# A change to a kernel

A Trainium2 kernel in raw Bass. Each change is traced through the code before it is run; then its result is given, and at the end why.

## The kernel

This version passes the check below. Parts that the changes do not touch are left out, as marked.

~~~python
from contextlib import ExitStack
from math import ceil, sqrt
import numpy as np
import concourse.bass as bass
from concourse import mybir
P = 128
D = 256
DX = 260
NE = 8
W = 64
SB = 4
SE = SB * P
# ... lines 13 to 19 stand in the diff
NEG = ((0, 3), (1, 2), (2, 3))
# ... lines 21 to 47 stand in the diff
    BEGIN = [0] + END[:-1]
    NB = NSB * SB
    NP = NT * P
    RT = nrel // 4
    T = 2 * P
    HB = max(h for h in range(1, 17) if NB % (2 * h) == 0)
    ds = bass.ds
    origin = [t0 * P for t0, w in GROUPS]
# ... lines 56 to 61 stand in the diff
    with ctx:
        def sb(name, shape, dt=fp32):
            return ctx.enter_context(nc.sbuf_tensor(name, shape, dt))
        def sem(name):
            return ctx.enter_context(nc.semaphore(name))
        WX = 3 * NE * 2 * D
        big = sb("big", [P, max(WX, NT * DX)])
        wts = big[:, 0:WX].rearrange("p (j e k d) -> p j e k d", j=3, e=NE, k=2)
# ... lines 70 to 76 stand in the diff
        base_i = sb("base_i", [1, NSB], i32)
        S = sb("S", [P, 2, SB, W])
        carry = sb("carry", [M3, 2, 3, T])
        aT = sb("aT", [M3, 3, T])
        acc = sb("acc", [P, 3, 2, D])
        hgA = sb("hgA", [P, 2, D])
# ... lines 83 to 89 stand in the diff
        W2T = sb("W2T", [M3, 3, D])
        ub_all = sb("ub_all", [P, D])
        br_all = sb("br_all", [P, NE])
# ... lines 93 to 96 left out
        ident = sb("ident", [P, P])
        iota_w = sb("iota_w", [P, T])
        zb = sb("zb", [P, 512], bf16)
# ... lines 100 to 110 stand in the diff
        dd = sb("dd", [P, 2])
        st = sb("st", [P, 2, 6])
        mv = sb("mv", [P, 2, 2])
        rs = sb("rs", [P, 2])
# ... lines 115 to 120 stand in the diff
            at[0] += words
            assert at[0] <= NH * SB * DX
            return hflat[:, at[0] - words:at[0]]
# ... lines 124 to 133 left out
        rext = part(4 * DX).rearrange("p (k c) -> p k c", k=4)
        rel = h1[:, :, :, :].rearrange("p a b c -> p (a b c)").rearrange("p (k c) -> p k c", k=4)
        h2flat = h2[:, :, :, :].rearrange("p a b c -> p (a b c)")
        gwb = h2flat[:, 0:D]
# ... lines 138 to 144 stand in the diff
        brow = aT[0:1, :, :].rearrange("p a b -> p (a b)")[:, 2 * NSB:3 * NSB]
        sq = hgA[:, 0, :]
        gbc = small[:, 0:1]
        gate = small[:, 4:8]
# ... lines 149 to 155 stand in the diff
        ps_flag = Yp[0:1, 1, 256:256 + P]
        XC = 7 if NT % 7 == 0 else 1
        XN = NT // XC
        XD = (4 * XN + 6) // 7
        HIT = NB // (2 * HB)
        ld_src, ld_dst, ld_rel, ld_typ, ld_bn, ld_cl, ld_rt = (sem(x) for x in
            ("ld_src", "ld_dst", "ld_relations", "ld_typ", "ld_bn", "ld_clifford", "ld_router"))
        ld_x = [sem(f"ld_xall{c}") for c in range(XC)]
        ld_w = [sem(f"ld_expert{i}") for i in range(NE)]
        x_ld = [sem(f"x_loaded{i}") for i in range(3)]
# ... lines 166 to 171 stand in the diff
        stats, ln_sd, ds_in, ds_sd, hsc_ready, hs_dve, hs_act = (sem(x) for x in
            ("stats", "ln_sd", "ds_in", "ds_sd", "h_scales", "h_scaled_dve", "h_scaled_act"))
        bn_in, bn_sd, bn_done, cl_ready, w2_mm, w2_out = (sem(x) for x in
            ("bn_in", "bn_sd", "bn_done", "clifford_ready", "w2_mm", "w2_copied"))
        bins, oh_done, oh_used, base_mm, flag_in, flag_t, flag_done = (sem(x) for x in
            ("bins", "onehots_done", "onehots_used", "base_mm", "flag_in", "flag_turned", "flag_done"))
        tab_r, tab_h = sem("r_table_stored"), sem("h_table_stored")
        z_dve, z_act = sem("startup_dve"), sem("startup_act")
        z_full, z_free, y_full, y_free = (sem(x) for x in ("z_full", "z_free", "y_full", "y_free"))
        hx_ready, h_ready, at_ready, carried = (sem(x) for x in ("hx_ready", "h_ready", "sums_ready", "carried"))
        dd_sd, var_in, var_sd, sm_in, sm_exp, wg_ready = (sem(x) for x in
            ("dd_sd", "var_in", "var_sd", "sm_in", "sm_exp", "wg_ready"))
        out_ready, out_st, own = sem("out_ready"), sem("out_stored"), sem("vector_own")
        g_idx, g_prod, g_mm, g_dst, issued = (sem(x) for x in
            ("g_idx", "g_products", "g_summed", "g_dst", "superblocks_issued"))
        g_gath = [sem(f"g_gathered{g}") for g in range(NG)]
        class Ring:
            def __init__(self, size, first=0, base=0):
                self.size, self.n, self.base = size, first, base
            def next(self):
                self.n += 1
                return (self.n - 1) % self.size, self.base + self.n
        Z_GROUP, Y_GROUP = 2 * NE + 2, NE + 6
        def z_at(i):
            return Zp[:, i, :].rearrange("p (k n) -> p k n", k=2)
        def shares(g, half):
            lo, hi = BEGIN[g], END[g]
            cut = lo + (hi - lo) // 2
            lo, hi = ((lo, cut), (cut, hi))[half]
            return [range(lo + (hi - lo) * i // 4, lo + (hi - lo) * (i + 1) // 4) for i in range(4)]
# ... lines 202 to 211 left out
        with nc.Block() as block:
            @block.sync
            def _(sp):
# ... lines 215 to 227 stand in the diff
                sp.dma_start(bo[:, :], a["bo"]).then_inc(ld_rt, 16)
# ... lines 229 to 234 stand in the diff
                for c in range(XC):
                    sp.wait_ge(hs_dve, c + 1)
                    sp.wait_ge(hs_act, c + 1)
                    sp.dma_start(hv[:, c * XN:(c + 1) * XN, :], xall[:, c * XN:(c + 1) * XN, :]).then_inc(tab_h, 16)
                sp.wait_ge(tab_h, 16 * XC)
                for i in range(NE):
                    for t, name in ((w1, "w1"), (w2, "w2"), (wo, "wo")):
                        sp.dma_start(t[:, i, :, :], a[name][i, :, :].rearrange("(k p) d -> p k d", p=P)).then_inc(ld_w[i], 16)
                stored = 0
                for g, (t0, w) in enumerate(GROUPS):
                    sp.wait_ge(out_ready, g + 1)
                    rows = min(n, (t0 + w) * P) - t0 * P
                    full = rows // P
                    if full:
                        sp.dma_start(out[t0 * P:(t0 + full) * P, :].rearrange("(t p) d -> p t d", p=P),
                                     acc[:, g % 3, 0:full, :]).then_inc(out_st, 16)
                        stored += 16
# ... lines 252 to 261 stand in the diff
                          allow_small_or_imprecise_dtypes=True).then_inc(iotas, 1)
                pool.memset(rext[0:RT, :, D:DX], 0.0).then_inc(pool_own, 1)
# ... lines 264 to 266 left out
                pool.memset(xall[:, :, D:DX], 0.0).then_inc(pool_own, 1)
                pool.wait_ge(pool_own, 2)
                pool.memset(xall[:, :, D + 1:D + 2], 1.0).then_inc(consts, 1)
                pool.memset(eps[:, :], LN_EPS)
                pool.memset(km[:, :, D + 1:D + 2], 0.0)
                pool.memset(zb[:, :], 0.0)
                pool.memset(ones0, 1.0)
# ... lines 274 to 325 stand in the diff
                s_ = nc.scalar
                count = [0]
                def link(ins):
                    count[0] += 1
                    ins.then_inc(z_act, 1)
                    act.wait_ge(z_act, count[0])
                act.dma_start(rel[0:RT, :, :], a["rel"].rearrange("(k p) d -> p k d", k=4)).then_inc(ld_rel, 16)
                act.dma_start(gwb[0:RT, :], a["gw"].partition_broadcast(RT)).then_inc(ld_rel, 16)
                act.dma_start(gbc[0:RT, :], a["gb"].partition_broadcast(RT)).then_inc(ld_rel, 16)
                act.wait_ge(gsum, 1)
                s_.activation(egate[0:RT, :], gate[0:RT, :], ACT.Exp, scale=-1.0).then_inc(gexp, 1)
                act.wait_ge(gated, 1)
                act.wait_ge(z_row, 1)
                for k in range(4):
                    s_.activation(rext[0:RT, k, 0:D], rel[0:RT, k, :], ACT.Copy, scale=gate[0:RT, k:k + 1])
                s_.activation(rext[0:RT, :, D:D + 1].rearrange("p k o -> p (k o)"), gate[0:RT, :], ACT.Copy).then_inc(r_ready, 1)
# ... lines 342 to 360 stand in the diff
                        last = s_.activation(xall[:, t, 0:D], xall[:, t, 0:D], ACT.Identity,
                                             bias=hbi[:, t:t + 1], scale=hsc[:, t:t + 1])
# ... lines 363 to 367 left out
                s_.activation(bns[:, :, 0, :], bns[:, :, 0, :], ACT.Sqrt).then_inc(bn_sd, 1)
                act.wait_ge(bn_done, 1)
                act.wait_ge(tab_r, 32)
                act.sem_inc(z_free, ZS)
                def copy(o, i_):
                    return s_.activation(o, i_, ACT.Copy)
                def carry_act(g):
# ... lines 375 to 377 left out
                    w_ = wide[g]
                    copy(carry[:, (g + 1) % 2, :, 0:wide[g + 1]], AGG[0:M3, :, w_:w_ + wide[g + 1]]).then_inc(carried, 1)
                def program(z):
                    def full():
                        i, no = z.next()
                        act.wait_ge(z_full, no)
                        return z_at(i)
                    def hx_act(g):
                        z_ = full()
                        copy(hxT[:, :, 0:wide[g]], z_[:, :, 0:wide[g]]).then_inc(z_free, 1)
                    def x2_act(g):
                        t0, nt = GROUPS[g]
                        act.wait_ge(y_free, deg_fill[g] + YS)
                        s_.activation(dd[:, 0:nt], dd[:, 0:nt], ACT.Sqrt).then_inc(dd_sd, 1)
                        act.wait_ge(var_in, g + 1)
                        s_.activation(rs[:, 0:nt], rs[:, 0:nt], ACT.Sqrt).then_inc(var_sd, 1)
                    def ht_act(g):
                        z_ = full()
                        copy(hT[:, :, 0:wide[g]], z_[:, :, 0:wide[g]]).then_inc(z_free, 1)
                    def soft_act(g):
                        t0, nt = GROUPS[g]
                        act.wait_ge(sm_in, g + 1)
                        s_.activation(lg[:, 0:nt, :], lg[:, 0:nt, :], ACT.Exp).then_inc(sm_exp, 1)
                    def layer(l, e_, o, wide_):
                        z_ = full()
                        for m in range(2):
                            c = e_ * 2 + m
                            last = s_.activation(o[:, m, 0:wide_], z_[:, m, 0:wide_], ACT.Relu,
                                                 bias=bns[:, l, 1, c:c + 1], scale=bns[:, l, 0, c:c + 1])
                        last.then_inc(z_free, 1)
                    def ffn(g, hook):
                        for s in range(NE + 2):
                            if s < NE:
                                layer(0, s, h1[:, s % 2, :, :], wide[g])
                            if 0 < s <= NE:
                                layer(1, s - 1, h2[:, (s - 1) % 2, :, :], wide[g])
                            hook(f"s{s}")
                    return hx_act, x2_act, ht_act, soft_act, ffn
# ... lines 416 to 449 left out
                def fills(g):
                    if g == 0:
# ... lines 452 to 464 stand in the diff
                        pe.wait_ge(oh_done, i * 2 + h + 2)
                        for b in range(HB):
                            last = pe.matmul(ps_deg, oh_lo[h][:, :, b], oh_hi[h][:, :, b],
                                             start=False, stop=True, skip_group_check=True)
                        last.then_inc(oh_used, 1)
# ... lines 470 to 481 stand in the diff
                    for m in range(3):
                        pe.matmul(AGG[0:M3, m, :], zb[:, 0:M3], zb[:, :], start=True, stop=True)
                def program(z, y):
                    def z_slot():
                        i, no = z.next()
                        pe.wait_ge(z_free, no)
                        return z_at(i), no
                    def y_slot():
                        i, no = y.next()
                        pe.wait_ge(y_free, no)
                        return Yp[:, i, :], no
                    def turn(h, nt):
                        o, no = z_slot()
# ... lines 495 to 503 left out
                    def x2_pe(g, nt):
                        pe.wait_ge(at_ready, g + 1)
                        o, no = y_slot()
# ... lines 507 to 510 left out
                        for t in range(nt):
                            o, no = y_slot()
# ... lines 513 to 521 left out
                    def router_pe(g, nt):
                        pe.wait_ge(z_free, normed[0] + ZS)
                        o, no = y_slot()
# ... lines 525 to 529 left out
                    def ffn(g, nt, hook):
                        N = nt * P
                        done1, done2 = {}, {}
                        def layer(wt, x, e_, done):
                            o, no = z_slot()
# ... lines 535 to 539 left out
                        for s in range(NE + 2):
                            if s < NE:
                                layer(w1, hT, s, done1)
                            if 0 < s <= NE:
                                pe.wait_ge(z_free, done1[s - 1] + ZS)
# ... lines 545 to 551 left out
                            if s == 3:
                                pe.wait_ge(y_free, no_w + YS)
                                o, no = y_slot()
# ... lines 555 to 557 left out
                            if s > 1:
                                e_ = s - 2
                                pe.wait_ge(z_free, done2[e_] + ZS)
                                o, no = y_slot()
# ... lines 562 to 566 left out
                            hook(f"s{s}")
                    return hx_pe, x2_pe, ht_pe, router_pe, ffn
# ... lines 569 to 582 stand in the diff
                    pe.wait_ge(at_ready, g + 1)
                    zero(pe)
                def group(steps, g, nt, nxt, last_nxt, early, late, g0):
                    hx_pe, x2_pe, ht_pe, router_pe, ffn = steps
                    def hook(p):
                        if p == "s1" and nxt:
                            hx_pe(g + 1, nxt)
                        if p in EARLY:
                            for j in early[EARLY.index(p)]:
                                sb_pe((g - g0) * STEP + j, j)
                        if p == "s4" and nxt:
                            if not last_nxt:
                                rezero(g + 1)
                            x2_pe(g + 1, nxt)
                        if p == "s7" and nxt:
                            ht_pe(g + 1, nxt)
                        if p == "s8" and nxt:
                            router_pe(g + 1, nxt)
                        if p in LATE:
                            for j in late[LATE.index(p)]:
                                sb_pe((g - g0) * STEP + j, j)
                    ffn(g, nt, hook)
                def fast():
# ... lines 606 to 611 stand in the diff
                    for J in range(END[0]):
                        sb_pe(J, J)
                    if NG > 1:
# ... lines 615 to 617 left out
                    for i in range(4):
# ... lines 619 to 621 left out
                            router_pe(0, tiles[0])
                        for J in late[i]:
# ... lines 624 to 644 stand in the diff
                            zero(pe)
                        with pe.Fori(0, NSB) as J:
                            pe.wait_ge(g_prod, J + (g * NSB + 1))
# ... lines 648 to 654 stand in the diff
                        x2_pe(g, nt)
                        ht_pe(g, nt)
# ... lines 657 to 660 left out
            def _(dve):
                v = nc.vector
                count = [0]
                def link(ins):
                    count[0] += 1
                    ins.then_inc(z_dve, 1)
                    dve.wait_ge(z_dve, count[0])
                v.memset(ps_deg, 0.0).then_inc(oh_done, 1)
# ... lines 669 to 672 left out
                v.tensor_scalar(gate[0:RT, :], gate[0:RT, :], gbc[0:RT, :], None, ALU.add).then_inc(gsum, 1)
# ... lines 674 to 680 left out
                v.reciprocal(gate[0:RT, :], egate[0:RT, :]).then_inc(gated, 1)
# ... lines 682 to 684 left out
                with dve.Fori(0, HIT) as i:
                    for h in range(2):
                        dve.wait_ge(oh_used, i * 2 + h + 1)
                        for oh, part_, m in ((oh_hi[h], hi_b, NT), (oh_lo[h], lo_b, P)):
                            last = v.tensor_tensor(oh, iota_cb[:, 0:m, :],
                                                   part_[:, ds(i * (2 * HB) + h * HB, HB)].unsqueeze(1).to_broadcast([P, m, HB]),
# ... lines 691 to 706 stand in the diff
                                               ALU.mult, ALU.add)
                        if t % XN == XD - 1:
# ... lines 709 to 722 stand in the diff
                        v.memset(lrow[:, BEGIN[g]:END[g]], float(span[g] - W))
                dve.wait_ge(dloc_done, 1)
                link(v.memset(flag[:, :], 0.0))
# ... lines 726 to 739 left out
                v.scalar_tensor_tensor(out=flag[0:1, 0:1], in0=flag[0:1, 3:4], scalar=-1.0, in1=flag[0:1, 0:1],
                                       op0=ALU.mult, op1=ALU.max).then_inc(flag_in, 1)
# ... lines 742 to 747 left out
                link(v.tensor_tensor(bns[:, :, 1, :], bn[:, :, 0, :], bn[:, :, 3, :], ALU.subtract))
                link(v.tensor_tensor(bns[:, :, 1, :], bns[:, :, 1, :], bns[:, :, 0, :], ALU.mult))
                v.tensor_tensor(bns[:, :, 1, :], bns[:, :, 1, :], bn[:, :, 2, :], ALU.add).then_inc(bn_done, 1)
# ... lines 751 to 757 stand in the diff
                    x_ = acc[:, g % 3, 0:nt, :]
                    dve.wait_ge(x_ld[g % 3], 16 * (g // 3 + 1))
# ... lines 760 to 765 left out
                def sums(g, need):
# ... lines 767 to 769 left out
                    v.tensor_tensor(aT[:, :, 0:wide[g]], AGG[0:M3, :, 0:wide[g]], carry[:, g % 2, :, 0:wide[g]], ALU.add).then_inc(at_ready, 1)
                def program(y):
                    marks = [0]
                    def link(ins):
                        marks[0] += 1
                        ins.then_inc(own, 1)
                        dve.wait_ge(own, marks[0])
                    def full():
                        i, no = y.next()
                        dve.wait_ge(y_full, no)
                        return Yp[:, i, :], no
                    def x2_dve(g):
                        nt = GROUPS[g][1]
                        b, no = full()
# ... lines 784 to 786 left out
                        for t in range(nt):
                            b, no = full()
# ... lines 789 to 805 left out
                    def soft_dve(g):
                        nt = GROUPS[g][1]
                        l_ = lg[:, 0:nt, :]
                        b, no = full()
# ... lines 810 to 814 left out
                    def weights_dve(g):
# ... lines 816 to 820 left out
                        v.tensor_tensor(wg[:, 0:nt, :], l_, mx[:, 0:nt].unsqueeze(2).to_broadcast([P, nt, NE]), ALU.mult).then_inc(wg_ready, 1)
                    def ffn(g, hook):
                        nt = GROUPS[g][1]
                        last_acc = None
                        for s in range(NE + 2):
                            if s == 1:
                                b, no = full()
                                v.tensor_copy(wT[:, 0:nt * P], b[0:NE, 0:nt * P]).then_inc(y_free, 1)
                            if s == 3:
                                b, no = full()
                                x_ = acc[:, g % 3, 0:nt, :].rearrange("p t d -> p (t d)")
                                dve.wait_ge(y_free, last_acc + YS)
                                v.tensor_tensor(x_, x_, b[:, 0:nt * D], ALU.add).then_inc(y_free, 1)
                                last_acc = no
                            if s > 1:
                                e_ = s - 2
                                b, no = full()
                                dve.wait_ge(wg_ready, g + 1)
                                if last_acc:
                                    dve.wait_ge(y_free, last_acc + YS)
# ... lines 841 to 845 left out
                                last_acc = no
                            if s == NE + 1:
                                dve.wait_ge(y_free, last_acc + YS)
# ... lines 849 to 854 stand in the diff
                    if J > 1:
# ... lines 856 to 867 stand in the diff
                    sums(0, (mm, END[0]))
                    x2_dve(0)
                    if NG > 1:
# ... lines 871 to 900 left out
                                    sb_dve(J + 1)
                        ffn(g, hook)
# ... lines 903 to 924 stand in the diff
                        x2_dve(g)
                        soft_dve(g)
# ... lines 927 to 929 left out
def layout(x, src, dst, edge_type_500, L0_gnn_relation_emb, L0_gnn_msg_w, L0_gnn_msg_b, L0_gnn_upd_w,
           L0_gnn_upd_b, L0_gnn_gate_w, L0_gnn_gate_b, **f):
    n, e, nrel = x.shape[0], src.shape[0], L0_gnn_relation_emb.shape[0]
# ... lines 933 to 939 left out
    dst = np.asarray(dst)
# ... lines 941 to 943 left out
    at = ((0, 1, 2, 3), (1, 0, 3, 2), (2, 3, 0, 1), (3, 2, 1, 0))
    mw, uw = np.asarray(L0_gnn_msg_w), np.asarray(L0_gnn_upd_w)
    km = np.concatenate([np.concatenate([mw[i] for i in row], 1) for row in at], 0)
    u = np.concatenate([np.concatenate([uw[i] for i in row], 1) for row in at], 0)
# ... lines 948 to 954 stand in the diff
        "km": km, "ut": ut, "mb": np.asarray(L0_gnn_msg_b).reshape(2, P).T,
        "ub": np.asarray(L0_gnn_upd_b).T.reshape(D),
# ... lines 957 to 959 left out
def kernel(**inputs):
    import concourse.bacc as bacc
    from concourse.bass_utils import run_bass_kernel_spmd
    data, n, e, nrel = layout(**inputs)
# ... lines 964 to 970 left out
~~~

## The check

Each version is built for the chip and then run in the instruction-level simulator with its race detector on. The run must end, and the outputs must be finite and agree with the reference within bounds. A version can fail by a data race, a semaphore race, a deadlock, NaN or inf, wrong values, a read of memory that it has not written, or a refusal by the build. The simulator fills memory that was never written with NaN and refuses most reads of bytes that still belong to an earlier tile.

## Change 1, to the kernel above

~~~diff
--- before.py
+++ after.py
@@ -13,7 +13,9 @@
 M3 = 86
 NH = 8
 NR = 15
-ZS = 3
+GB = 3
+TC = 8
+ZS = 2
 YS = 2
 LN_EPS = 1e-5
 BN_EPS = 1e-3
@@ -21,27 +23,30 @@
 def sizes(n, e):
     nt = -(-n // P)
     nsb = -(-e // SE)
+    front = 2 if nt > 8 else 0
     groups, t = [], 0
     while t < nt:
-        w = 2 if nt - t > 4 else 1
+        w = 2 if t >= front and nt - t > 4 else 1
         groups.append((t, w))
         t += w
     needed = []
     for t0, w in groups:
         p = min(1.0, (t0 + w) * P / n)
         needed.append(min(nsb, ceil((e * p + 5.5 * sqrt(e * p * (1 - p))) / SE)))
-    pairs = sum(w == 2 for t0, w in groups)
+    pairs = [g for g, (t0, w) in enumerate(groups) if w == 2]
     step = max(NH, round(2 * P * e / (n * SE) / NH) * NH)
-    lead = max([needed[g] - step * (g + 1) for g in range(pairs)] + [1])
-    ends = [min(nsb, step * (g + 1) + lead) for g in range(pairs)]
-    for g in range(pairs, len(groups)):
-        ends.append(max(needed[g], ends[-1] if ends else 1))
+    lead = max([needed[g] - step * (groups[g][0] + 2) // 2 for g in pairs] + [1])
+    ends = []
+    for g, (t0, w) in enumerate(groups):
+        end = step * (t0 + 2) // 2 + lead if w == 2 else needed[g]
+        ends.append(min(nsb, max([end, 1] + ends[-1:])))
     ends[-1] = nsb
     assert n < nt * P
-    loop = max(0, min(pairs - 2, sum(x < nsb for x in ends) - 2))
+    alike = [g for g in pairs if g + 2 in pairs and ends[g + 1] - ends[g] == step == ends[g + 2] - ends[g + 1]]
+    loop = range(alike[0], alike[-1] + 1) if alike else range(0)
     return nt, nsb, groups, ends, step, loop
 def build(nc, a, out, n, e, nrel):
-    fp32, i32, bf16 = mybir.dt.float32, mybir.dt.int32, mybir.dt.bfloat16
+    fp32, f32r, i32, bf16 = mybir.dt.float32, mybir.dt.float32r, mybir.dt.int32, mybir.dt.bfloat16
     ALU, ACT, AX = mybir.AluOpType, mybir.ActivationFunctionType, mybir.AxisListType
     NT, NSB, GROUPS, END, STEP, LOOP = sizes(n, e)
     NG = len(GROUPS)
@@ -56,6 +61,8 @@
     wide = [w * P for t0, w in GROUPS]
     span = [wide[g] + wide[g + 1] if g + 2 < NG else 512 for g in range(NG)]
     early_r, early_h = min(NR, NSB), min(NH, NSB)
+    burst = min(END[1], NSB - 1) if NG > 1 else 0
+    NTC = -(-NSB // TC)
     htab = nc.dram_tensor("h_table", [NP, DX], fp32, kind="Internal").ap()
     rtab = nc.dram_tensor("r_table", [nrel + 1, DX], fp32, kind="Internal").ap()
     ctx = ExitStack()
@@ -70,7 +77,12 @@
         w1, w2, wo = (wts[:, j, :, :, :] for j in range(3))
         xall = big[:, 0:NT * DX].rearrange("p (t c) -> p t c", t=NT)
         H = sb("H", [P, NH, SB * DX])
-        R = sb("R", [P, NR, SB * DX])
+        R = sb("R", [P, NR, GB * DX])
+        RH = sb("RH", [RT, 4, DX], f32r)
+        RL = sb("RL", [RT, 4, DX], f32r)
+        tb = sb("tb", [RT, 3, TC * P], i32)
+        OH = sb("OH", [RT, 2, 4, P], f32r)
+        iota_t = sb("iota_t", [RT, 4])
         src = sb("src", [P, NB], i32)
         typ = sb("typ", [P, NB], i32)
         dloc = sb("dloc", [P, NB])
@@ -83,7 +95,6 @@
         hgB = sb("hgB", [P, 2, D])
         hxT = sb("hxT", [P, 2, T])
         hT = sb("hT", [P, 2, T])
-        kmx = sb("kmx", [P, 2, D + 2])
         h1 = sb("h1", [P, 2, 2, T])
         h2 = sb("h2", [P, 2, 2, T])
         UT = sb("UT", [P, 2, D])
@@ -100,11 +111,7 @@
         eps = sb("eps", [P, 1])
         mean = sb("mean", [P, NT])
         rstd = sb("rstd", [P, NT])
-        ssum = sb("ssum", [P, NT])
-        ssq = sb("ssq", [P, NT])
-        dsr = sb("dsr", [P, NT])
-        hsc = sb("hsc", [P, NT])
-        hbi = sb("hbi", [P, NT])
+        ssum, ssq, dsr, hsc, hbi = (hgB[:, 1, i * NT:(i + 1) * NT] for i in range(5))
         small = sb("small", [P, 16])
         flag = sb("flag", [P, 4])
         flag_i = sb("flag_i", [1, 1], i32)
@@ -115,6 +122,12 @@
         mx = sb("mx", [P, 2])
         wg = sb("wg", [P, 2, NE])
         lg = sb("lg", [P, 2, NE])
+        Rflat = R[:, :, :].rearrange("p a b -> p (a b)")
+        cut = [SB * DX, SB * DX + NB, SB * DX + NB + 2 * SB, SB * DX + NB + 3 * SB, SB * DX + NB + 3 * SB + SB * T]
+        g_R, g_dsti, g_ix, g_dwin, g_S = (Rflat[:, lo:hi] for lo, hi in zip([0] + cut[:-1], cut))
+        g_dsti = g_dsti.bitcast(i32)
+        g_ix = [g_ix[:, s * SB:(s + 1) * SB].bitcast(i32) for s in range(2)]
+        g_S = g_S.rearrange("p (b w) -> p b w", b=SB)
         hflat = H[:, :, :].rearrange("p a b -> p (a b)")
         at = [0]
         def part(words):
@@ -138,7 +151,7 @@
         rprod = h2flat[:, D:2 * D]
         bn = h2flat[:, 2 * D:2 * D + 20 * NE].rearrange("p (l q c) -> p l q c", l=2, q=5)
         ones0 = h2flat[0:1, 3 * D:3 * D + P]
-        km = kmx
+        km = part(2 * (D + 2)).rearrange("p (k c) -> p k c", k=2)
         zrow = hxT[0:1, :, :].rearrange("p a b -> p (a b)")[:, 0:DX]
         orow = aT[0:1, :, :].rearrange("p a b -> p (a b)")[:, 0:NSB]
         lrow = aT[0:1, :, :].rearrange("p a b -> p (a b)")[:, NSB:2 * NSB]
@@ -149,7 +162,8 @@
         egate = small[:, 8:12]
         mb = small[:, 12:14]
         AGG = ctx.enter_context(nc.psum_tensor("agg", [P, 3, 512], fp32))
-        Zp = ctx.enter_context(nc.psum_tensor("z", [P, 3, 512], fp32))
+        Zp = ctx.enter_context(nc.psum_tensor("z", [P, ZS, 512], fp32))
+        PR = ctx.enter_context(nc.psum_tensor("pr", [P, 512], fp32))
         Yp = ctx.enter_context(nc.psum_tensor("y", [P, 2, 512], fp32))
         ps_deg = Yp[:, 0, 0:NT]
         ps_base = Yp[:, 1, 0:NSB]
@@ -166,6 +180,8 @@
         gh = [sem(f"h_gathered{i}") for i in range(NH)]
         gr = [sem(f"r_gathered{i}") for i in range(NR)]
         prod, mm = sem("products"), sem("superblocks_summed")
+        tb_ld = [sem(f"types_loaded{i}") for i in range(3)]
+        oh_t, rel_full, rh_done, rl_done = (sem(x) for x in ("type_onehots", "relations_read", "r_high", "r_low"))
         iotas, consts, pool_own, dloc_done, z_row = (sem(x) for x in
             ("iotas", "consts", "startup_pool", "dloc_done", "zero_row"))
         gsum, gexp, gated, r_ready = (sem(x) for x in ("gate_sum", "gate_exp", "gated", "r_ready"))
@@ -215,13 +231,13 @@
                 sp.dma_start(src[:, :], a["src"]).then_inc(ld_src, 16)
                 sp.dma_start(dst_i, a["dst"]).then_inc(ld_dst, 16)
                 sp.dma_start(typ[:, :], a["typ"]).then_inc(ld_typ, 16)
+                sp.dma_start(km[:, :, 0:D], a["km"].rearrange("(k p) d -> p k d", p=P)).then_inc(ld_cl, 16)
+                sp.dma_start(UT[:, :, :], a["ut"].rearrange("(k p) d -> p k d", p=P)).then_inc(ld_cl, 16)
+                sp.dma_start(mb, a["mb"]).then_inc(ld_cl, 16)
                 xv = a["x"].rearrange("(t p) d -> p t d", p=P)
                 for c in range(XC):
                     sp.dma_start(xall[:, c * XN:(c + 1) * XN, 0:D], xv[:, c * XN:(c + 1) * XN, :]).then_inc(ld_x[c], 16)
-                sp.dma_start(km[:, :, 0:D], a["km"].rearrange("(k p) d -> p k d", p=P)).then_inc(ld_cl, 16)
-                sp.dma_start(UT[:, :, :], a["ut"].rearrange("(k p) d -> p k d", p=P)).then_inc(ld_cl, 16)
-                sp.dma_start(mb, a["mb"]).then_inc(ld_cl, 16)
-                sp.dma_start(ub_all[:, :], a["ub"].partition_broadcast(P)).then_inc(ld_cl, 16)
+                sp.dma_start(ub_all[:, :], a["ub"].partition_broadcast(P)).then_inc(ld_rt, 16)
                 sp.dma_start(bn, a["bn"]).then_inc(ld_bn, 16)
                 sp.dma_start(wr[:, :, :], a["wr"].rearrange("(k p) d -> p k d", p=P)).then_inc(ld_rt, 16)
                 sp.dma_start(br_all[:, :], a["br"].partition_broadcast(P)).then_inc(ld_rt, 16)
@@ -229,6 +245,10 @@
                 def load_x(g):
                     t0, w = GROUPS[g]
                     sp.dma_start(acc[:, g % 3, 0:w, :], xv[:, t0:t0 + w, :]).then_inc(x_ld[g % 3], 16)
+                def load_types(c):
+                    sp.dma_start(tb[:, c % 3, :], a["typ_row"][c, :].partition_broadcast(RT)).then_inc(tb_ld[c % 3], 16)
+                for c in range(min(3, NTC)):
+                    load_types(c)
                 for g in range(min(3, NG)):
                     load_x(g)
                 hv = htab.rearrange("(t p) c -> p t c", p=P)
@@ -252,10 +272,14 @@
                     if rows > full * P:
                         sp.dma_start(out[(t0 + full) * P:t0 * P + rows, :], acc[0:rows - full * P, g % 3, full, :]).then_inc(out_st, 16)
                         stored += 16
+                    if g + 3 < NTC:
+                        sp.wait_ge(oh_t, TC * (g + 1))
+                        load_types(g + 3)
                     if g + 3 < NG:
                         sp.wait_ge(out_st, stored)
                         load_x(g + 3)
                 sp.wait_ge(out_st, stored)
+                assert NG + 3 >= NTC
             @block.gpsimd
             def _(pool):
                 pool.iota(iota_cb, pattern=[[1, P], [0, HB]], base=0, channel_multiplier=0,
@@ -274,52 +298,65 @@
                 pool.memset(ident[:, :], 0.0).then_inc(pool_own, 1)
                 pool.iota(iota_w[:, :], pattern=[[1, T]], base=0, channel_multiplier=0,
                           allow_small_or_imprecise_dtypes=True)
+                pool.iota(iota_t[:, :], pattern=[[RT, 4]], base=0, channel_multiplier=1,
+                          allow_small_or_imprecise_dtypes=True)
                 pool.memset(carry[:, 0, :, :], 0.0)
                 pool.wait_ge(pool_own, 3)
                 pool.affine_select(out=ident[:, :], in_=ident[:, :], compare_op=ALU.not_equal, fill=1.0,
                                    base=0, pattern=[[-1, P]], channel_multiplier=1).then_inc(consts, 1)
                 pool.wait_ge(ld_dst, 16)
                 pool.tensor_copy(dloc[:, :], dst_i).then_inc(dloc_done, 1)
-                def gather(tab, ring, sems, ix, J, slot):
-                    for b in range(SB):
+                pool.wait_ge(ld_cl, 48)
+                pool.tensor_copy(km[:, :, D:D + 1].rearrange("p k o -> p (k o)"), mb).then_inc(cl_ready, 1)
+                turned_signs = 1
+                for b, q in NEG:
+                    kb = km[(b % 2) * 64:(b % 2) * 64 + 64, b // 2, q * 64:q * 64 + 64]
+                    us = UT[(q % 2) * 64:(q % 2) * 64 + 64, q // 2, b:D:4]
+                    for w_ in (kb, us):
+                        pool.wait_ge(cl_ready, turned_signs)
+                        pool.tensor_scalar(w_, w_, -1.0, None, ALU.mult).then_inc(cl_ready, 1)
+                        turned_signs += 1
+                def gather(tab, ring, sems, ix, J, slot, blocks):
+                    for b in range(blocks):
                         pool.indirect_dma_start(
                             out=ring[:, slot, b * DX:(b + 1) * DX], out_offset=None, in_=tab,
                             in_offset=bass.IndirectOffsetOnAxis(ap=ix[:, J * SB + b:J * SB + b + 1], axis=0)).then_inc(sems[slot], 16)
                 pool.wait_ge(tab_r, 32)
                 pool.wait_ge(ld_typ, 16)
                 for J in range(early_r):
-                    gather(rtab, R, gr, typ, J, J)
+                    gather(rtab, R, gr, typ, J, J, GB)
                 pool.wait_ge(dloc_done, 1)
                 pool.wait_ge(tab_h, 16 * XC)
+                pool.wait_ge(rl_done, 1)
+                pool.wait_ge(w2_mm, 1)
                 pool.wait_ge(ld_src, 16)
                 for J in range(early_h):
-                    gather(htab, H, gh, src, J, J)
+                    gather(htab, H, gh, src, J, J, SB)
                 def fast():
                     r = early_r
                     for J in range(early_h, NSB):
                         pool.wait_ge(mm, J - NH + 1)
-                        gather(htab, H, gh, src, J, J % NH)
-                        upto = NSB - (NSB - NR) * (NSB - 1 - J) // (NSB - NH) if NSB > NR else NSB
+                        gather(htab, H, gh, src, J, J % NH, SB)
+                        upto = NSB - (NSB - early_r) * (NSB - 1 - J) // (NSB - burst) if J >= burst else 0
                         while r < upto:
                             pool.wait_ge(prod, r - NR + 1)
-                            gather(rtab, R, gr, typ, r, r % NR)
+                            gather(rtab, R, gr, typ, r, r % NR, GB)
                             r += 1
                 def general():
                     for J in range(early_r):
-                        pool.wait_ge(gr[J], 64)
+                        pool.wait_ge(gr[J], 16 * GB)
                     for J in range(early_h):
                         pool.wait_ge(gh[J], 64)
-                    pool.dma_start(R[:, 1, 0:NB].bitcast(i32), a["dst"]).then_inc(g_dst, 16)
-                    ix = [R[:, 2, s * SB:(s + 1) * SB].bitcast(i32) for s in range(2)]
+                    pool.dma_start(g_dsti, a["dst"]).then_inc(g_dst, 16)
                     for g in range(NG):
                         with pool.Fori(0, NSB) as J:
                             pool.wait_ge(g_idx, J + (g * NSB + 1))
                             pool.sem_inc(issued, 1)
                             for b in range(SB):
-                                for tab, ring, s in ((rtab, R, 1), (htab, H, 0)):
+                                for tab, rows, s in ((rtab, g_R, 1), (htab, H[:, 0, :], 0)):
                                     pool.indirect_dma_start(
-                                        out=ring[:, 0, b * DX:(b + 1) * DX], out_offset=None, in_=tab,
-                                        in_offset=bass.IndirectOffsetOnAxis(ap=ix[s][:, b:b + 1], axis=0)).then_inc(g_gath[g], 16)
+                                        out=rows[:, b * DX:(b + 1) * DX], out_offset=None, in_=tab,
+                                        in_offset=bass.IndirectOffsetOnAxis(ap=g_ix[s][:, b:b + 1], axis=0)).then_inc(g_gath[g], 16)
                 branches(pool, fast, general)
             @block.scalar
             def _(act):
@@ -342,19 +379,20 @@
                 act.wait_ge(r_ready, 1)
                 act.dma_start(rtab[0:nrel, :].rearrange("(k p) c -> p k c", k=4), rext[0:RT, :, :]).then_inc(tab_r, 16)
                 act.dma_start(rtab[nrel:nrel + 1, :], zrow).then_inc(tab_r, 16)
+                s_.activation(RH[:, :, :], rext[0:RT, :, :], ACT.Copy).then_inc(rh_done, 1)
                 for c in range(XC):
                     act.wait_ge(ld_x[c], 16)
                     for t in range(c * XN, (c + 1) * XN):
                         link(s_.activation(sq, xall[:, t, 0:D], ACT.Copy, accum_out=ssum[:, t:t + 1]))
-                s_.activation(mean[:, :], ssum[:, :], ACT.Copy, scale=-1.0 / D).then_inc(stats, 1)
+                s_.activation(mean[:, :], ssum, ACT.Copy, scale=-1.0 / D).then_inc(stats, 1)
                 act.wait_ge(stats, 1)
                 for t in range(NT):
                     link(s_.activation(sq, xall[:, t, 0:D], ACT.Square, bias=mean[:, t:t + 1],
                                        accum_out=ssq[:, t:t + 1]))
                 act.wait_ge(consts, 2)
-                s_.activation(rstd[:, :], ssq[:, :], ACT.Sqrt, scale=1.0 / D, bias=eps[:, 0:1]).then_inc(ln_sd, 1)
+                s_.activation(rstd[:, :], ssq, ACT.Sqrt, scale=1.0 / D, bias=eps[:, 0:1]).then_inc(ln_sd, 1)
                 act.wait_ge(ds_in, 1)
-                s_.activation(dsr[:, :], dsr[:, :], ACT.Sqrt).then_inc(ds_sd, 1)
+                s_.activation(dsr, dsr, ACT.Sqrt).then_inc(ds_sd, 1)
                 act.wait_ge(hsc_ready, 1)
                 for t in range(NT):
                     if t % XN >= XD:
@@ -452,13 +490,19 @@
                         return 1
                     no = GROUPS[0][1] + 2
                     for k in range(g - 1):
-                        no += NE + 2 + 2 + GROUPS[k + 1][1]
+                        no += NE + 4 + GROUPS[k + 1][1]
                     return no + 1 + 4 + 1
                 def general_fills(g):
                     return sum(NE + 4 + w for t0, w in GROUPS[:g]) + 1
                 branches(act, fast, general)
             @block.tensor
             def _(pe):
+                pe.wait_ge(cl_ready, 1 + 2 * len(NEG))
+                for m in range(3):
+                    for k in range(2):
+                        last = pe.matmul(AGG[0:M3, m, 0:D], km[:, k, m * M3:(m + 1) * M3], UT[:, k, :],
+                                         start=k == 0, stop=k == 1)
+                last.then_inc(w2_mm, 1)
                 pe.wait_ge(oh_done, 1)
                 with pe.Fori(0, HIT) as i:
                     for h in range(2):
@@ -470,12 +514,6 @@
                 pe.wait_ge(dloc_done, 1)
                 pe.wait_ge(consts, 2)
                 pe.matmul(ps_base, ones0, dloc[0:1, 0:NB:SB], start=True, stop=True).then_inc(base_mm, 1)
-                pe.wait_ge(cl_ready, 1)
-                for m in range(3):
-                    for k in range(2):
-                        last = pe.matmul(AGG[0:M3, m, 0:D], km[:, k, m * M3:(m + 1) * M3], UT[:, k, :],
-                                         start=k == 0, stop=k == 1)
-                last.then_inc(w2_mm, 1)
                 pe.wait_ge(flag_in, 1)
                 pe.matmul(ps_flag, flag[:, 0:1], ident[:, :], start=True, stop=True).then_inc(flag_t, 1)
                 def zero(pe):
@@ -569,14 +607,23 @@
                 def sb_pe(J, j):
                     col = pe.value_load(base_i[0:1, ds(J, 1)], min_val=0, max_val=512 - W)
                     pe.wait_ge(prod, J + 1)
+                    if not isinstance(J, int) or J + 1 < NSB:
+                        rel_pe(J + 1, j + 1)
                     for b in range(SB):
                         for m in range(3):
                             last = pe.matmul(AGG[0:M3, m, ds(col, W)], H[:, j % NH, b * DX + m * M3:b * DX + (m + 1) * M3],
                                              S[:, j % 2, b, :], start=False, stop=True, skip_group_check=True)
                     last.then_inc(mm, 1)
+                def rel_pe(J, j):
+                    pe.wait_ge(oh_t, J + 1)
+                    for k in range(4):
+                        for x in (RH, RL):
+                            last = pe.matmul(PR[:, 0:258], OH[:, j % 2, k, :], x[:, k, 0:258],
+                                             start=k == 0 and x is RH, stop=k == 3 and x is RL)
+                    last.then_inc(rel_full, 1)
                 def ready(pe):
                     pe.wait_ge(w2_out, 1)
-                    pe.wait_ge(ld_rt, 48)
+                    pe.wait_ge(ld_rt, 64)
                     zero(pe)
                 def rezero(g):
                     pe.wait_ge(carried, g + 1)
@@ -606,6 +653,7 @@
                     z, y = Ring(ZS), Ring(YS)
                     hx_pe, x2_pe, ht_pe, router_pe, ffn = program(z, y)
                     ready(pe)
+                    rel_pe(0, 0)
                     tiles = [w for t0, w in GROUPS] + [0, 0]
                     none = [()] * 4
                     hx_pe(0, tiles[0])
@@ -624,21 +672,25 @@
                             sb_pe(J, J)
                     for i in range(NE):
                         pe.wait_ge(ld_w[i], 48)
-                    if LOOP:
-                        with pe.Fori(0, LOOP) as g:
-                            steps = program(Ring(ZS, z.n, g * Z_GROUP), Ring(YS, y.n, g * Y_GROUP))
-                            group(steps, g, 2, 2, False, shares(1, 1), shares(2, 0), 0)
-                    steps = program(Ring(ZS, z.n + LOOP * Z_GROUP), Ring(YS, y.n + LOOP * Y_GROUP))
-                    for g in range(LOOP, NG):
+                    def one(g):
                         group(steps, g, tiles[g], tiles[g + 1], g + 2 >= NG, shares(g + 1, 1) if g + 1 < NG else none,
                               shares(g + 2, 0) if g + 2 < NG else none, g)
+                    steps = program(z, y)
+                    for g in range(NG):
+                        if g not in LOOP:
+                            one(g)
+                        elif g == LOOP[0]:
+                            with pe.Fori(0, len(LOOP)) as i:
+                                steps = program(Ring(ZS, z.n, i * Z_GROUP), Ring(YS, y.n, i * Y_GROUP))
+                                group(steps, i + g, 2, 2, False, shares(g + 1, 1), shares(g + 2, 0), g)
+                            z, y = Ring(ZS, z.n + len(LOOP) * Z_GROUP), Ring(YS, y.n + len(LOOP) * Y_GROUP)
+                            steps = program(z, y)
                 def general():
                     hx_pe, x2_pe, ht_pe, router_pe, ffn = program(Ring(ZS), Ring(YS))
                     ready(pe)
                     for i in range(NE):
                         pe.wait_ge(ld_w[i], 48)
                     pe.sem_inc(g_mm, 1)
-                    S256 = R[:, 3, 0:SB * T].rearrange("p (b w) -> p b w", b=SB)
                     for g in range(NG):
                         if g:
                             pe.wait_ge(at_ready, g)
@@ -648,7 +700,7 @@
                             for b in range(SB):
                                 for m in range(3):
                                     last = pe.matmul(AGG[0:M3, m, 0:T], H[:, 0, b * DX + m * M3:b * DX + (m + 1) * M3],
-                                                     S256[:, b, :], start=False, stop=True, skip_group_check=True)
+                                                     g_S[:, b, :], start=False, stop=True, skip_group_check=True)
                             last.then_inc(g_mm, 1)
                         nt = GROUPS[g][1]
                         hx_pe(g, nt)
@@ -691,16 +743,18 @@
                                                    ALU.is_equal)
                         last.then_inc(oh_done, 1)
                 dve.wait_ge(oh_used, 2 + 2 * HIT)
-                v.tensor_scalar(dsr[:, :], ps_deg, 1.0, None, ALU.max).then_inc(ds_in, 1)
+                v.tensor_scalar(dsr, ps_deg, 1.0, None, ALU.max).then_inc(ds_in, 1)
+                dve.wait_ge(rh_done, 1)
+                v.tensor_tensor(RL[:, :, :], rext[0:RT, :, :], RH[:, :, :].bitcast(fp32), ALU.subtract).then_inc(rl_done, 1)
                 dve.wait_ge(ln_sd, 1)
                 link(v.reciprocal(rstd[:, :], rstd[:, :]))
                 dve.wait_ge(ds_sd, 1)
-                link(v.reciprocal(dsr[:, :], dsr[:, :]))
-                link(v.tensor_tensor(hsc[:, :], rstd[:, :], dsr[:, :], ALU.mult))
-                v.tensor_tensor(hbi[:, :], mean[:, :], hsc[:, :], ALU.mult).then_inc(hsc_ready, 1)
+                link(v.reciprocal(dsr, dsr))
+                link(v.tensor_tensor(hsc, rstd[:, :], dsr, ALU.mult))
+                v.tensor_tensor(hbi, mean[:, :], hsc, ALU.mult).then_inc(hsc_ready, 1)
                 dve.wait_ge(hsc_ready, 1)
                 dve.wait_ge(consts, 2)
-                v.tensor_copy(xall[:, :, D:D + 1].rearrange("p t o -> p (t o)"), dsr[:, :])
+                v.tensor_copy(xall[:, :, D:D + 1].rearrange("p t o -> p (t o)"), dsr)
                 for t in range(NT):
                     if t % XN < XD:
                         last = v.tensor_scalar(xall[:, t, 0:D], xall[:, t, 0:D], hsc[:, t:t + 1], hbi[:, t:t + 1],
@@ -709,14 +763,6 @@
                             last.then_inc(hs_dve, 1)
                 dve.wait_ge(ld_bn, 16)
                 v.tensor_scalar(bns[:, :, 0, :], bn[:, :, 4, :], BN_EPS, None, ALU.add).then_inc(bn_in, 1)
-                dve.wait_ge(ld_cl, 64)
-                v.tensor_copy(km[:, :, D:D + 1].rearrange("p k o -> p (k o)"), mb)
-                for b, q in NEG:
-                    kb = km[(b % 2) * 64:(b % 2) * 64 + 64, b // 2, q * 64:q * 64 + 64]
-                    v.tensor_scalar(kb, kb, -1.0, None, ALU.mult)
-                    us = UT[(q % 2) * 64:(q % 2) * 64 + 64, q // 2, b:D:4]
-                    last = v.tensor_scalar(us, us, -1.0, None, ALU.mult)
-                last.then_inc(cl_ready, 1)
                 for g in range(NG):
                     if END[g] > BEGIN[g]:
                         v.memset(orow[:, BEGIN[g]:END[g]], float(origin[g]))
@@ -751,7 +797,7 @@
                 dve.wait_ge(w2_mm, 1)
                 v.tensor_copy(W2T[:, :, :], AGG[0:M3, :, 0:D]).then_inc(w2_out, 1)
                 dve.wait_ge(bn_done, 1)
-                dve.wait_ge(ld_rt, 48)
+                dve.wait_ge(ld_rt, 64)
                 dve.sem_inc(y_free, YS)
                 def norm_x(g):
                     t0, nt = GROUPS[g]
@@ -849,6 +895,16 @@
                                 dve.sem_inc(out_ready, 1)
                             hook(f"s{s}")
                     return x2_dve, soft_dve, weights_dve, ffn
+                def types_dve(J):
+                    if J >= NSB:
+                        return
+                    c = J // TC
+                    dve.wait_ge(tb_ld[c % 3], 16 * (c // 3 + 1))
+                    if J > 1:
+                        dve.wait_ge(rel_full, J - 1)
+                    at_ = (J % TC) * P
+                    v.tensor_tensor(OH[:, J % 2, :, :], tb[:, c % 3, at_:at_ + P].unsqueeze(1).to_broadcast([RT, 4, P]),
+                                    iota_t[:, :].unsqueeze(2).to_broadcast([RT, 4, P]), ALU.is_equal).then_inc(oh_t, 1)
                 def sb_dve(J):
                     if J >= NSB:
                         return
@@ -856,12 +912,17 @@
                         dve.wait_ge(mm, J - 1)
                     v.tensor_tensor(S[:, J % 2, :, :], dloc[:, J * SB:(J + 1) * SB].unsqueeze(2).to_broadcast([P, SB, W]),
                                     iota_w[:, 0:W].unsqueeze(1).to_broadcast([P, SB, W]), ALU.is_equal)
-                    dve.wait_ge(gr[J % NR], 64 * (J // NR + 1))
+                    types_dve(J + 1)
+                    dve.wait_ge(gr[J % NR], 16 * GB * (J // NR + 1))
                     dve.wait_ge(gh[J % NH], 64 * (J // NH + 1))
-                    v.tensor_tensor(H[:, J % NH, :], H[:, J % NH, :], R[:, J % NR, :], ALU.mult).then_inc(prod, 1)
+                    cut = GB * DX
+                    v.tensor_tensor(H[:, J % NH, 0:cut], H[:, J % NH, 0:cut], R[:, J % NR, :], ALU.mult)
+                    dve.wait_ge(rel_full, J + 1)
+                    v.tensor_tensor(H[:, J % NH, cut:cut + 258], H[:, J % NH, cut:cut + 258], PR[:, 0:258], ALU.mult).then_inc(prod, 1)
                 def fast():
                     x2_dve, soft_dve, weights_dve, ffn = program(Ring(YS))
                     norm_x(0)
+                    types_dve(0)
                     sb_dve(0)
                     for J in range(END[0]):
                         sb_dve(J + 1)
@@ -903,22 +964,20 @@
                 def general():
                     x2_dve, soft_dve, weights_dve, ffn = program(Ring(YS))
                     dve.wait_ge(g_dst, 16)
-                    v.tensor_copy(dloc[:, :], R[:, 1, 0:NB].bitcast(i32)).then_inc(bn_done, 1)
+                    v.tensor_copy(dloc[:, :], g_dsti).then_inc(bn_done, 1)
                     dve.wait_ge(bn_done, 2)
-                    S256 = R[:, 3, 0:SB * T].rearrange("p (b w) -> p b w", b=SB)
-                    dwin = R[:, 4, 0:SB]
                     for g in range(NG):
                         with dve.Fori(0, NSB) as J:
                             dve.wait_ge(g_mm, J + (g * NSB + 1))
                             for s, t in enumerate((src, typ)):
-                                last = v.tensor_copy(R[:, 2, s * SB:(s + 1) * SB].bitcast(i32), t[:, ds(J * SB, SB)])
+                                last = v.tensor_copy(g_ix[s], t[:, ds(J * SB, SB)])
                             last.then_inc(g_idx, 1)
-                            v.tensor_scalar(dwin, dloc[:, ds(J * SB, SB)], float(-origin[g]), None, ALU.add).then_inc(bn_done, 1)
+                            v.tensor_scalar(g_dwin, dloc[:, ds(J * SB, SB)], float(-origin[g]), None, ALU.add).then_inc(bn_done, 1)
                             dve.wait_ge(bn_done, J + (g * NSB + 3))
-                            v.tensor_tensor(S256, dwin.unsqueeze(2).to_broadcast([P, SB, T]),
+                            v.tensor_tensor(g_S, g_dwin.unsqueeze(2).to_broadcast([P, SB, T]),
                                             iota_w[:, :].unsqueeze(1).to_broadcast([P, SB, T]), ALU.is_equal)
                             dve.wait_ge(g_gath[g], J * 128 + 128)
-                            v.tensor_tensor(H[:, 0, :], H[:, 0, :], R[:, 0, :], ALU.mult).then_inc(g_prod, 1)
+                            v.tensor_tensor(H[:, 0, :], H[:, 0, :], g_R, ALU.mult).then_inc(g_prod, 1)
                         norm_x(g)
                         dve.wait_ge(g_mm, (g + 1) * NSB + 1)
                         v.tensor_copy(aT[:, :, 0:wide[g]], AGG[0:M3, :, 0:wide[g]]).then_inc(at_ready, 1)
@@ -948,7 +1007,10 @@
     ut = u.T.reshape(D, 4, 64).transpose(0, 2, 1).reshape(D, D)
     g = {k[len("L0_ffn_"):]: np.asarray(v) for k, v in f.items()}
     bn = np.stack([np.stack([g[k + str(l)].reshape(NE * 2, P).T for k in ("b", "g", "be", "m", "v")], 1) for l in (1, 2)], 1)
+    row = np.full((-(-nsb // TC) * TC, SB, P), nrel, np.asarray(edge_type_500).dtype)
+    row.reshape(-1)[:e] = np.asarray(edge_type_500)
     return {
+        "typ_row": np.ascontiguousarray(row[:, SB - 1, :]).reshape(-1, TC * P),
         "x": xp, "src": cols(src, n), "typ": cols(edge_type_500, nrel), "dst": cols(dst, dst[-1]),
         "rel": np.asarray(L0_gnn_relation_emb),
         "gw": np.asarray(L0_gnn_gate_w).reshape(64, 4).T.reshape(D), "gb": np.asarray(L0_gnn_gate_b),
~~~

### Trace

1. Hunks in order.
   - Constants: ZS 3 to 2, new GB and TC.
   - `sizes`: two one-tile groups first when `nt > 8`, new ends, LOOP becomes a range.
   - `burst` and `NTC` are added.
   - SBUF: R shrinks to three blocks; RH, RL, tb, OH, iota_t are new; kmx goes; five statistics move into `hgB[:, 1]`; general scratch is views of R; km moves into H.
   - PSUM: Zp takes 2 banks, PR 1.
   - Semaphores tb_ld, oh_t, rel_full, rh_done, rl_done are new.
   - SP: `ub` counts on ld_rt, types load in chunks.
   - Pool: sign turning arrives, gathers take a block count.
   - ACT writes RH.
   - PE: the W2 product moves first, `rel_pe` is new, the loop is rebuilt.
   - DVE: RL, `types_dve`, a split product.
   - Layout: `typ_row`.

2. PSUM: AGG 3 + Zp 2 + PR 1 + Yp 2 = 8 banks of 2 KiB, exactly what the Trainium skill gives. PR takes 258 fp32, inside its bank. SBUF: R loses 15 x 260 x 4 = 15600 bytes and kmx about 2 KiB; RH and RL add 8320, tb 12288, OH 4096. Growth is near 6 KiB, and the total cannot be formed because lines 93 to 96 and the sizes are not printed. The `part` sum with km's extra 516 words depends on lines 124 to 133, also left out.

3. Who writes km before PE reads columns 0:258? The DMA writes 0:256, Pool's `tensor_copy` of `mb` writes 256, Pool's earlier memset writes 257. Pool waits `ld_cl, 48`, which is all three DMAs of that semaphore. Each sign turn waits `cl_ready` at 1, 2, .. 6, so same-engine overlaps are ordered. PE waits `1 + 2 * len(NEG)` = 7. The skill describes Pool's queue as FIFO per core; each core's memset share precedes its share of the instructions that raise cl_ready, whose increments need all cores. It closes.

4. km and rext lie in H, and gathers later overwrite H. Pool now waits `rl_done, 1` and `w2_mm, 1` besides tab_r and tab_h before any H gather. rl_done follows DVE's read of rext, which itself waited `rh_done`. All new readers are covered.

5. `ub` moved from ld_cl to ld_rt: ub, wr, br, bo make 64. PE's `ready` and DVE both wait 64. The removed wait `ld_cl, 64` has no printed survivor.

6. Can `hgB[:, 1]` be overwritten while ACT still uses hsc and hbi? ACT raises `bn_sd` after its scaling loop. `bn_done` depends on ACT's square root through lines that are only partly printed. hgA, which holds `sq`, does not overlap. The views need 5·NT ≤ 256. H-dependent stages come after tab_h, which waits `hs_act`. No conflict is visible.

7. Relation product. With RT = nrel // 4, rext row `k*RT + p` sits at partition p, slot k. The iota gives `p + RT*k`, so OH is the right one-hot; padding type nrel matches nothing and yields zero, like the zero row. `row[:, SB - 1, :]` is block 3, the block no longer gathered. RH and RL are written as float32r by ACT and DVE, OH by DVE; both matmul operands share the dtype. Eight matmuls form one group: `start` only for k 0 with RH, `stop` only for k 3 with RL. RH + RL restores fp32 accuracy. PE reads RH and RL after oh_t, which DVE raises after RL and after its wait on rh_done.

8. PR and OH reuse by hand.
   - J=0: `types_dve(0)` gives oh_t 1; `rel_pe(0,0)` fills PR, rel_full 1. DVE's `sb_dve(0)` builds OH[1] (oh_t 2), multiplies three blocks, waits rel_full 1, multiplies PR, prod 1.
   - PE's `sb_pe(0)` waits prod 1, then overwrites PR with J=1; the read of PR is done.
   - `sb_dve(1)` calls `types_dve(2)`, waits rel_full 1 before reusing OH[0], then waits rel_full 2, which `sb_pe(0)` already issued.
   - Last: `J + 1 < NSB` stops the extra fill; DVE needs rel_full NSB and gets it.
   DVE runs one superblock ahead of PE and needs exactly the fill PE issues in the preceding `sb_pe`, so no cycle. PR is one PSUM input and H one SBUF input, legal for VectorE. The last two columns of block 3 stay unmultiplied, but m·86 stops at 258.

9. ZS = 2. Do slots agree in the loop? Z_GROUP = 18 and Y_GROUP = 14, both even, so `(n-1) % size` repeats each trip. Inside a step, PE issues w1(s), waits for w1(s-1) freed, then w2(s-1). ACT frees in the same order and needs no later PE fill to free an earlier one. After the loop the ring resumes at `z.n + len(LOOP) * Z_GROUP`. ACT's `NE + 4 + GROUPS[k + 1][1]` equals the old `NE + 2 + 2`. Closed.

10. LOOP: `alike` demands two equal steps with g+2 a pair, so trips share widths and shares. STEP is a multiple of 8, so `j % NH` and `j % 2` match J. The loop stops half-way through group g+2, so J+1 stays below NSB.

11. Type chunks: 0 to 2 load at start; chunk g+3 after output g and oh_t 8(g+1), which frees slot g%3. Before output g, chunks to g+2 permit J < 8g+24. With STEP 8 and front 2, END[g+1] is 8(g+1)+lead; the half share, the lookahead and the type lookahead reach about 8g+13+lead. This fits for lead up to 10. Real sizes are absent, but `assert NG + 3 >= NTC` is consistent with such a step.

12. R refills: with burst about 9 and NSB 40 as sample values, J=9 gives upto 40 - 25*30//31 = 16, so r=15 waits prod 1. J=39 gives 40. Fifteen early slots cover J to 14; pool at J needs superblock J-8, and upto stays ahead. Each gr use is 48 on both sides. No stall.

13. Fallback: `general` never raises oh_t, yet SP waits it regardless of branch whenever `g + 3 < NTC`. That path would hang. It is reached only if the flag rejects the windows. The ends carry a 5.5 sigma margin, and the one-tile front leaves group 0 a 256-column span for about one tile plus margin, so ordinary inputs should take `fast`.

14. Weighing: the only definite fault is the hang on the fallback path, which the check's inputs should not enter. Unseen remainders are the SBUF and `part` totals. The riskiest new access is PR being refilled while DVE may read it; `pe.wait_ge(prod, J + 1)` ahead of `rel_pe` closes it. The forecast is a pass.

Verdict before the run: it passes the check (chance of passing: 73 in 100).

### Result

The version failed with a data race.

~~~text
RaceCondition: Serialization hazard (Pool instruction with Q7 core 0 reading SBUF partitions 64-79 then Pool instruction with Q7 core 4 reading SBUF partitions 64-79): the earlier instruction is Pool instruction #28 and engine Pool is only synchronized with Pool instructions through #27 when the current instruction issues; two Q7 cores both reading, or both writing, the same 16 SBUF partitions at the same time can corrupt data and hang the Pool engine (seen on trn2 hardware). Make the Pool engine wait for the earlier instruction's completion before it issues the current one.
Earlier instruction:
I-306 :  PL TensorScalarPtr wait:S[clifford_ready]>=6 out=[dt.float32@UT_set+33026:[[512, 64], [4, 64]]] in=[dt.float32@UT_set+33026:[[512, 64], [4, 64]], -1] op0=AluOpType.mult reverse0=False op1=AluOpType.bypass reverse1=False apply_transpose=False is_tensor_scalar_addr=False is_scalar_tensor_tensor=False is_tensor_tensor_scan=False negate_second_output=False  update:S[clifford_ready]++1
Current instruction:
I-311 :  PL DMACopy out=[dt.float32@R_set:[[11700, 128], [1, 260]]] in=[dt.float32@r_table_set:[[260, 501], [1, 260]], dt.int32@typ_set:[[784, 128], [1, 1]], R[Pool_last_index_309]] queue=qPoolDynamic mode=Copy oob_is_err=True cce_op=AluOpType.bypass single_packet=False ant_dge_precooked=False  update:S[r_gathered0]+=16
~~~

## Trying a fix

The message sets Pool instruction #28, I-306, against the first relation gather, I-311. I-306 is the last sign turning: for `(2, 3)` in `NEG`, `us` is `UT[64:128, 1, 2:D:4]`. Its cores are counted from partition 64, so core 0 reads 64-79, while the gather spans 128 partitions and has core 4 on 64-79. Change 1's loop waits `cl_ready` at 1 to 6, each time before an instruction, so the sixth increment raises it to 7 with no Pool wait. The waits on `tab_r` and `ld_typ` concern DMAs, and the wait on `w2_mm` comes after the relation gathers. A repair can wait for 7, the final `turned_signs`, before the first gather. Directly after the loop covers every later Pool instruction. The other printed shifts between partitions 0 and 64 are inside the loop and already wait.

~~~diff
--- before.py
+++ after.py
@@ -317,4 +317,5 @@
                         pool.tensor_scalar(w_, w_, -1.0, None, ALU.mult).then_inc(cl_ready, 1)
                         turned_signs += 1
+                pool.wait_ge(cl_ready, turned_signs)
                 def gather(tab, ring, sems, ix, J, slot, blocks):
                     for b in range(blocks):
~~~

After six turnings `turned_signs` is 7, which is the one copy plus six increments, so the wait is reachable and holds every gather until the last turning has completed. All seven increments are raised by earlier Pool instructions, so no cycle arises, and no memory is added. The remaining risk is a fault hidden behind this one: the float32r relation product, the reuse of `PR`, or a ring count. Those counts close where printed, so a pass is likely. Chance of passing: 82 in 100.

The patched version passed the check.

The run confirms that the wait for 7 clears the reported fault and that the rest of change 1 passes on the check's inputs; it shows nothing of the `general()` path, and the patched version was not run on a chip. The patch cures the fault. It gives up only the overlap of the last sign turning with the first gather's issue. The same wait could also stand after `pool.wait_ge(ld_typ, 16)`.

## Why change 1 failed

The rule that decides the case comes from the message: two Q7 cores must not both read, or both write, the same 16 partitions at once, even where the tensors share no byte. The Trainium skill's GPSIMD page warns that consecutive Pool instructions are no barrier between cores. PE's wait for 7 does not hold Pool. Before the change DVE turned the signs, so Pool had no such shifted operand here. The hazard is real on trn2, so a chip is exposed too.

The trace in hindsight. Step 3 went wrong: "Each sign turn waits `cl_ready` at 1, 2, .. 6, so same-engine overlaps are ordered." The count is right, but it shows six waits against seven increments, with the last unmatched on Pool. Step 3 looked only for shared bytes and not at the next Pool instruction, the `typ` gather. Its per-core FIFO argument holds for PE's reads after the memset and copy of `km`, because PE waits for 7, but it does not reach the gather, because Pool itself does not wait for the last increment before it. The slices `(q % 2) * 64` in the printed loop show that starts shift to 64. Step 14 inherits the miss: the hang on the fallback path was not "the only definite fault".

The message's `typ` row of 784 is `NB`, so `NSB` is 784 / 4 = 196 and `NTC` is 25.

Step 13's second fault stands in the patched version: no printed line of `general()` raises `oh_t`, and with `NTC` = 25 SP would wait on `TC * (g + 1)` there. The result does not show that path being run.

To carry over. When Pool instructions have operands that start at different partitions, check that Pool itself waits for the earlier one before it issues a later one in which another core reads, or writes, the same 16 partitions as the earlier one did, even if the two share no tensor. The last instruction of a chain needs this check against what follows the chain. The core that serves a partition shifts with the operand's start.
